# Degrees of two early row groups: part of each row sum moved from loaded adjacency rows to column sums of blocks already on chip

A Trainium2 kernel in raw Bass, reviewed for correctness before it was run.

## The reference

~~~python
import numpy as np
import jax
import jax.numpy as jnp
def _softmax(x, axis=-1):
    return jax.nn.softmax(x, axis=axis)
def _gelu(x):
    return jax.nn.gelu(x, approximate=True)
def _silu(x):
    return jax.nn.silu(x)
def _sigmoid(x):
    return jax.nn.sigmoid(x)
def _layernorm(x, axis=-1, eps=1e-05):
    m = jnp.mean(x, axis=axis, keepdims=True)
    v = jnp.var(x, axis=axis, keepdims=True)
    return (x - m) / jnp.sqrt(v + eps)
def _scatter_add(tgt, idx, src, axis=0):
    return tgt.at[idx].add(src)
def _segment_sum(src, seg, n):
    return jax.ops.segment_sum(src, seg, n)
kernel_name = 'mk_adj_resnorm_d1_adj_r2_9b4b28'
def setup_inputs(seed: int=0):
    np.random.seed(seed)
    _w = jnp.asarray
    def _rec_inputs():
        import jax
        import jax.numpy as jnp
        _gk = jax.random.key(seed)
        x = -0.0005207 + 1.001 * jax.random.normal(jax.random.fold_in(_gk, 1), (4096, 128), jnp.float32)
        _a = jax.random.bernoulli(jax.random.fold_in(_gk, 2), 0.000976562, (4096, 4096))
        _a = jnp.logical_or(_a, jnp.eye(4096, dtype=bool))
        _af = _a.astype(jnp.float32)
        _af = _af * jax.random.uniform(jax.random.fold_in(_gk, 3), (4096, 4096), jnp.float32, 0.05, 1)
        adj = _af
        return (x, adj)
    x, adj = _rec_inputs()
    def _L0_gnn_setup():
        import jax, jax.numpy as jnp
        import numpy as np
        N, IN_DIM, HID = (4096, 128, 128)
        def _gcn_layer(x, adj, W, b):
            d_inv_sqrt = (jnp.sum(adj, axis=1) + 1e-09) ** (-0.5)
            msg = d_inv_sqrt[:, None] * adj * d_inv_sqrt[None, :] @ x
            return jax.nn.relu(msg @ W + b)
        key = jax.random.key(seed)
        ks = jax.random.split(key, 9)
        feature_x = jax.random.normal(ks[0], (N, IN_DIM), dtype=jnp.float32)
        spatial_x = jax.random.normal(ks[1], (N, IN_DIM), dtype=jnp.float32)
        adj = jax.random.uniform(ks[2], (N, N), dtype=jnp.float32)
        s_in = 1.0 / np.sqrt(IN_DIM)
        s_hid = 1.0 / np.sqrt(2 * HID)
        W_f = jax.random.uniform(ks[3], (IN_DIM, HID), dtype=jnp.float32, minval=-s_in, maxval=s_in)
        b_f = jax.random.uniform(ks[4], (HID,), dtype=jnp.float32, minval=-s_in, maxval=s_in)
        W_s = jax.random.uniform(ks[5], (IN_DIM, HID), dtype=jnp.float32, minval=-s_in, maxval=s_in)
        b_s = jax.random.uniform(ks[6], (HID,), dtype=jnp.float32, minval=-s_in, maxval=s_in)
        W_att = jax.random.uniform(ks[7], (2 * HID, 1), dtype=jnp.float32, minval=-s_hid, maxval=s_hid)
        b_att = jax.random.uniform(ks[8], (1,), dtype=jnp.float32, minval=-s_hid, maxval=s_hid)
        return {'feature_x': feature_x, 'spatial_x': spatial_x, 'adj': adj, 'W_f': W_f, 'b_f': b_f, 'W_s': W_s, 'b_s': b_s, 'W_att': W_att, 'b_att': b_att}
    _L0_gnn_all = _L0_gnn_setup()
    _L0_gnn_in = {k: v for k, v in _L0_gnn_all.items() if k in ('spatial_x', 'W_f', 'b_f', 'W_s', 'b_s', 'W_att', 'b_att')}
    del _L0_gnn_all
    return {'x': x, 'adj': adj, 'L0_gnn_spatial_x': _L0_gnn_in['spatial_x'], 'L0_gnn_W_f': _L0_gnn_in['W_f'], 'L0_gnn_b_f': _L0_gnn_in['b_f'], 'L0_gnn_W_s': _L0_gnn_in['W_s'], 'L0_gnn_b_s': _L0_gnn_in['b_s'], 'L0_gnn_W_att': _L0_gnn_in['W_att'], 'L0_gnn_b_att': _L0_gnn_in['b_att']}
def reference(x, adj, L0_gnn_spatial_x, L0_gnn_W_f, L0_gnn_b_f, L0_gnn_W_s, L0_gnn_b_s, L0_gnn_W_att, L0_gnn_b_att):
    import jax
    import jax.numpy as jnp
    def _L0_gnn_ref(feature_x, spatial_x, adj, W_f, b_f, W_s, b_s, W_att, b_att):
        import jax, jax.numpy as jnp
        import numpy as np
        N, IN_DIM, HID = (4096, 128, 128)
        def _gcn_layer(x, adj, W, b):
            d_inv_sqrt = (jnp.sum(adj, axis=1) + 1e-09) ** (-0.5)
            msg = d_inv_sqrt[:, None] * adj * d_inv_sqrt[None, :] @ x
            return jax.nn.relu(msg @ W + b)
        H_f = _gcn_layer(feature_x, adj, W_f, b_f)
        H_s = _gcn_layer(spatial_x, adj, W_s, b_s)
        H_cat = jnp.concatenate([H_f, H_s], axis=1)
        attn = jax.nn.sigmoid(H_cat @ W_att + b_att)
        return attn * H_f + (1.0 - attn) * H_s
    x = _layernorm(x + _L0_gnn_ref(x, L0_gnn_spatial_x, adj, L0_gnn_W_f, L0_gnn_b_f, L0_gnn_W_s, L0_gnn_b_s, L0_gnn_W_att, L0_gnn_b_att), axis=-1)
    return x
_drawn_inputs = setup_inputs
def setup_inputs(seed=0):
    import zlib
    import numpy as np
    out = dict(_drawn_inputs(seed))
    spreads = {}
    factors = {'L0_gnn_b_f': 3.271, 'L0_gnn_b_s': 2.998, 'L0_gnn_W_att': 5.685}
    for name, (base, spread) in spreads.items():
        noise = np.random.default_rng([zlib.crc32(name.encode()), seed]).standard_normal(out[name].shape)
        drawn = base * np.exp(spread * noise) if base else spread * noise
        out[name] = jnp.asarray(drawn.astype(out[name].dtype))
    for name, factor in factors.items():
        out[name] = (out[name] * factor).astype(out[name].dtype)
    return out
~~~

## The kernel before

This version passed the check below.

~~~python
from contextlib import ExitStack
import concourse.bass as bass
from concourse import mybir
ALU = mybir.AluOpType
ACT = mybir.ActivationFunctionType
AX = mybir.AxisListType
F32 = mybir.dt.float32
F32R = mybir.dt.float32r
P = 128
IB = 512
GT = 4
RAWS = 3
SPLITS = 3
NATS = 3
YRING = 8
ROWS = 12
PIECED = 2
def plan(T):
    G = T // GT
    runs, items = [], []
    def spread(gs, tiles):
        new = [len(runs) + i for i in range(len(gs))]
        runs.extend((g, tiles, i) for i, g in enumerate(gs))
        items.extend([(e, t) for e in new] for t in tiles)
    def column(gs, tiles, pairs=4):
        new = [len(runs) + i for i in range(len(gs))]
        runs.extend((g, tiles, i % pairs) for i, g in enumerate(gs))
        blocks = [(e, t) for e in new for t in tiles]
        items.extend(blocks[i:i + 4] for i in range(0, len(blocks), 4))
    low_gs, high_gs = list(range(4)), list(range(4, G))
    for tiles in ([0, 1], [2, 3]):
        spread(low_gs, tiles)
        column(high_gs, tiles)
    for s in range(1, G - 2):
        tiles = list(range(s * GT, (s + 1) * GT))
        if s < G - 3:
            spread(low_gs, tiles)
            column(high_gs, tiles)
        else:
            column(high_gs[2:] + low_gs + high_gs[:2], tiles, 3)
    first = len(runs)
    s6, s7 = list(range((G - 2) * GT, (G - 1) * GT)), list(range((G - 1) * GT, T))
    runs.extend((g, s6 + s7, g % 3) for g in range(G))
    order = [(0, s6), (1, s6), (0, s7), (1, s7)] + [(g, s) for g in range(2, G) for s in (s6, s7)]
    items.extend([(first + g, t) for t in s] for g, s in order)
    return runs, items
def build(nc, At, adj, xs_in, W_f, W_s, b_f, b_s, W_att, b_att, out):
    N = adj.shape[0]
    F = W_f.shape[0]
    H = W_f.shape[1]
    H2 = 2 * H
    T = N // P
    G = T // GT
    assert F == P and H == P and T % GT == 0 and G == 8
    runs, items = plan(T)
    K = len(items)
    FINAL = K - 2 * G
    FIRST_LAST = len(runs) - G
    BLK = GT * IB
    assert K == T * G // GT
    def sweeps(k):
        order, i = [], 0
        while i < GT:
            n = i
            while n < GT and items[k][n][0] == items[k][i][0]:
                n += 1
            order += [(j, half) for half in range(2) for j in range(i, n)]
            i = n
        return order
    done_no, last_signal, end_item = {}, {}, {}
    for k in range(K):
        for j, half in sweeps(k):
            e, t = items[k][j]
            if t == runs[e][1][-1]:
                done_no[e, half] = len(done_no) + 1
                last_signal[k] = ("half", len(done_no))
                end_item[e] = k
        j, half = sweeps(k)[-1]
        e, t = items[k][j]
        if t != runs[e][1][-1]:
            last_signal[k] = ("early", 1 + sum(s == "early" for s, n in last_signal.values()))
    evac_order = sorted(range(len(runs)), key=lambda e: done_no[e, 0])
    evac_no = {e: i for i, e in enumerate(evac_order)}
    ends = [end_item[FIRST_LAST + g] for g in range(G)]
    def same_pair_before(e):
        return max((evac_no[d] for d in range(e) if runs[d][2] == runs[e][2]), default=None)
    def same_group_before(e):
        return max((evac_no[d] for d in range(e) if runs[d][0] == runs[e][0]), default=None)
    BY_COLUMN = [G - 2, G - 1]
    FULL = (G - 2) * GT
    OWN_COLUMNS = 2 * G
    parts = {k: [] for k in range(K)}
    for k, r in [(0, 0), (1, 1), (5, 3), (8, 4), (9, 5), (10, 6), (11, 7)]:
        parts[k] = [2 * r, 2 * r + 1]
    parts[3], parts[4] = [4], [5]
    for n, k in zip(range(16, 24), [13, 14, 15, 16, 16, 17, 17, 18]):
        parts[k].append(n)
    for n in range(24, 36):
        parts[n - 5].append(n)
    for n in range(36, 2 * FULL):
        parts[31 + (n - 36) * 8 // 11].append(n)
    for i in range(2 * GT):
        parts[FINAL - 8 + i * 6 // 8].append(2 * FULL + i)
    def tile_of(n):
        return n // 2 if n < 2 * FULL else FULL + n - 2 * FULL
    def last_part(r):
        return 2 * r + 1 if r < FULL else 2 * FULL + r - FULL
    def summed_blocks(k):
        return [j for j, (e, t) in enumerate(items[k])
                if OWN_COLUMNS <= k < FINAL and runs[e][0] in BY_COLUMN]
    def blocks_summed(k):
        return sum(len(summed_blocks(i)) for i in range(k + 1))
    SHARED = [0, 1, 3]
    X_AFTER = {6: 1, 12: 2, 20: 3, 28: 4, 36: 5, 39: 6, 43: 7}
    EVACUATE_FIRST = [k for k in range(K) if k < 2 * G or k in (17, 25, 33)]
    COLLECT = FINAL - 6
    def y_position(r):
        whole = next(k for k in range(K) if last_part(r) in parts[k])
        s = r // GT
        if s < 2:
            return whole
        free = (s - 1) * G + 2
        return max(whole, free) if r < FULL else max(whole, free, COLLECT + 4)
    y_at = {k: [] for k in range(K)}
    for r in range(T):
        y_at[y_position(r)].append(r)
    H_F, H_S, H_ALL = slice(0, H), slice(H, H2), slice(0, H2)
    DIF = slice(H2, H2 + F)
    L_MIX, L_JOIN, L_SQUARE, L_NORM = 4, 5, 6, 7
    TAIL = G - 1
    PAIRS = [range(u, u + 2) for u in range((G - 1) * GT, T, 2)]
    def group_at(k, lag):
        return next((g for g in range(G) if FINAL + (ends[g] - FINAL) + lag == k), None)
    At_v = At.rearrange("(k p c) -> k p c", p=P, c=BLK)
    adj_v = adj.rearrange("(r p) (h c) -> r h p c", p=P, h=2)
    adj_ends = adj.rearrange("(r p) (q c) -> r p q c", p=P, q=4)[:, :, 0::3, :]
    xs_v = xs_in.rearrange("(m p t f) -> m p t f", p=P, t=GT, f=H2)
    out_v = out.rearrange("(r p) f -> r p f", p=P)
    bf_v = b_f.rearrange("(a h) -> a h", a=1).to_broadcast([P, H])
    bs_v = b_s.rearrange("(a h) -> a h", a=1).to_broadcast([P, H])
    watt_v = W_att.rearrange("h a -> a h").to_broadcast([P, H2])
    batt_v = b_att.rearrange("(a h) -> a h", a=1).to_broadcast([P, 1])
    with ExitStack() as ctx:
        def sb(name, shape, dt=F32):
            return ctx.enter_context(nc.sbuf_tensor(name, shape, dt))
        def ps(name, shape, dt=F32):
            return ctx.enter_context(nc.psum_tensor(name, shape, dt))
        def sem(name):
            return ctx.enter_context(nc.semaphore(name))
        raw = sb("raw", [P, RAWS, BLK])
        nat = sb("nat", [P, NATS, N // 2])
        Ah = sb("Ah", [P, SPLITS, BLK], F32R)
        Al = sb("Al", [P, SPLITS, BLK], F32R)
        acc = sb("acc", [P, G, 2, IB])
        Yh = sb("Yh", [P, YRING, H2], F32R)
        Yl = sb("Yl", [P, YRING, H2], F32R)
        xs = sb("xs", [P, T, H2])
        rs = sb("rs", [P, T, 2])
        rs0 = sb("rs0", [P, 2, 5])
        S = sb("S", [P, len(BY_COLUMN), IB])
        ones = sb("ones", [P, 1])
        dg = sb("dg", [P, T])
        D = sb("D", [P, T])
        mhalf = sb("mhalf", [P, GT])
        epsc = sb("epsc", [P, GT])
        Wfs = sb("Wfs", [P, H2])
        bias = sb("bias", [P, H2])
        watt = sb("watt", [P, H2])
        batt = sb("batt", [P, 1])
        fin = sb("fin", [P, ROWS, H2 + F])
        lg = sb("lg", [P, T])
        att = sb("att", [P, T])
        st6 = sb("st6", [P, 6])
        mv = sb("mv", [P, T, 2])
        vare = sb("vare", [P, T])
        rstd = sb("rstd", [P, T])
        shift = sb("shift", [P, T])
        less = sb("less", [P, T])
        ysum = sb("ysum", [P, T])
        ysq = sb("ysq", [P, T])
        dsum = sb("dsum", [P, T - FULL])
        share = sb("share", [P, GT])
        zero = sb("zero", [P, GT])
        tiny = sb("tiny", [P, GT])
        sums = ps("sums", [P, 4, 2, IB])
        raw_in = [sem(f"raw_in{i}") for i in range(RAWS)]
        raw1_in = [sem(f"raw1_in{i}") for i in range(GT)]
        nat_in = [sem(f"nat_in{i}") for i in range(NATS)]
        x_first = sem("x_first")
        xs_sem = [sem(f"xs_in{i}") for i in range(G)]
        const_in = sem("const_in")
        pool_const = sem("pool_const")
        rs_act = sem("rs_act")
        rs_dve = sem("rs_dve")
        part_ok = sem("part_ok")
        block_sum_ok = sem("block_sum_ok")
        collected = sem("collected")
        column_ok = sem("column_ok")
        dg_ok = sem("dg_ok")
        D_ok = sem("D_ok")
        Yh_ok = sem("Yh_ok")
        Yl_ok = sem("Yl_ok")
        high_ok = sem("high_ok")
        low_ok = sem("low_ok")
        early_done = sem("early_done")
        half_done = sem("half_done")
        evac_ok = sem("evac_ok")
        w_ok = sem("w_ok")
        z_ok = sem("z_ok")
        relu_ok = sem("relu_ok")
        dif_ok = sem("dif_ok")
        res_ok = sem("res_ok")
        logit_ok = sem("logit_ok")
        ysq_ok = sem("ysq_ok")
        dsum_ok = sem("dsum_ok")
        gate_ok = sem("gate_ok")
        y_ok = sem("y_ok")
        stats_ok = sem("stats_ok")
        aggr_ok = sem("aggr_ok")
        vare_ok = sem("vare_ok")
        rstd_ok = sem("rstd_ok")
        less_ok = sem("less_ok")
        shift_ok = sem("shift_ok")
        norm_ok = sem("norm_ok")
        stored = sem("stored")
        block = ctx.enter_context(nc.Block())
        def item_done(eng, k):
            which, n = last_signal[k]
            eng.wait_ge(half_done if which == "half" else early_done, n)
        def raw_here(eng, k, piece):
            if k == 1:
                eng.wait_ge(raw1_in[piece], 16)
            else:
                slot = k % RAWS
                eng.wait_ge(raw_in[slot], 16 * (k // RAWS + (0 if slot == 1 else 1)))
        def pieces(k):
            return [(i, i + 1) for i in range(GT)] if k < PIECED else [(0, GT)]
        def nat_here(eng, n):
            eng.wait_ge(nat_in[n % NATS], 16 * (n // NATS + 1))
        def part_summed(eng, n):
            eng.wait_ge(rs_act, n + 1)
            if n in SHARED:
                eng.wait_ge(rs_dve, SHARED.index(n) + 1)
        @block.sync
        def _(sp):
            def load_item(k):
                if k >= RAWS:
                    sp.wait_ge(low_ok, GT * (k - RAWS + 1))
                    if summed_blocks(k - RAWS):
                        sp.wait_ge(block_sum_ok, blocks_summed(k - RAWS))
                if k == 1:
                    for i in range(GT):
                        sp.dma_start(raw[:, k, i * IB:(i + 1) * IB],
                                     At_v[k, :, i * IB:(i + 1) * IB]).then_inc(raw1_in[i], 16)
                else:
                    sp.dma_start(raw[:, k % RAWS, :], At_v[k]).then_inc(raw_in[k % RAWS], 16)
            def load_part(n):
                r = tile_of(n)
                if n >= NATS:
                    part_summed(sp, n - NATS)
                if r < FULL:
                    sp.dma_start(nat[:, n % NATS, :], adj_v[r, n % 2]).then_inc(nat_in[n % NATS], 16)
                else:
                    sp.dma_start(nat[:, n % NATS, :].rearrange("p (q c) -> p q c", q=2),
                                 adj_ends[r]).then_inc(nat_in[n % NATS], 16)
            def load_x(m):
                sp.dma_start(xs[:, m * GT:(m + 1) * GT, :], xs_v[m]).then_inc(xs_sem[m], 16)
            sp.dma_start(xs[:, 0:1, :], xs_v[0, :, 0:1, :]).then_inc(x_first, 16)
            for k in range(K):
                for n in parts[k]:
                    load_part(n)
                if k == 1:
                    sp.dma_start(xs[:, 1:GT, :], xs_v[0, :, 1:GT, :]).then_inc(xs_sem[0], 16)
                load_item(k)
                if k in X_AFTER:
                    load_x(X_AFTER[k])
                if k == 3 * G:
                    sp.dma_start(Wfs[:, 0:H], W_f).then_inc(const_in, 16)
                    sp.dma_start(Wfs[:, H:H2], W_s).then_inc(const_in, 16)
                    sp.dma_start(bias[:, 0:H], bf_v).then_inc(const_in, 16)
                    sp.dma_start(bias[:, H:H2], bs_v).then_inc(const_in, 16)
                    sp.dma_start(watt[:, :], watt_v).then_inc(const_in, 16)
                    sp.dma_start(batt[:, :], batt_v).then_inc(const_in, 16)
            for r in range(T):
                sp.wait_ge(norm_ok, r + 1)
                sp.dma_start(out_v[r], xs[:, r, 0:F]).then_inc(stored, 16)
            sp.wait_ge(stored, 16 * T)
        @block.tensor
        def _(pe):
            def block_of(k, j, half):
                e, t = items[k][j]
                g, tiles, pair = runs[e]
                first, last = t == tiles[0], t == tiles[-1]
                to = sums[:, pair, half, :]
                hs = slice(half * H, (half + 1) * H)
                cols = slice(j * IB, (j + 1) * IB)
                high, low = Ah[:, k % SPLITS, cols], Al[:, k % SPLITS, cols]
                pe.matmul(to, Yh[:, t % YRING, hs], high, start=first, stop=False)
                pe.matmul(to, Yl[:, t % YRING, hs], high, start=False, stop=False)
                mm = pe.matmul(to, Yh[:, t % YRING, hs], low, start=False, stop=last)
                if last:
                    mm.then_inc(half_done, 1)
                return mm
            def weigh(g):
                pe.wait_ge(evac_ok, 2 * (evac_no[FIRST_LAST + g] + 1))
                if g >= 1:
                    pe.wait_ge(z_ok, GT * g)
                for q in range(GT):
                    for half in range(2):
                        mm = pe.matmul(sums[:, 3, q // 2, (q % 2) * H2 + half * H:(q % 2) * H2 + (half + 1) * H],
                                       acc[:, g, half, q * P:(q + 1) * P],
                                       Wfs[:, half * H:(half + 1) * H], start=True, stop=True)
                    mm.then_inc(w_ok, 1)
            def collect():
                pe.wait_ge(block_sum_ok, blocks_summed(FINAL))
                pe.wait_ge(evac_ok, 2 * (max(evac_no[e] for e in range(FIRST_LAST) if runs[e][2] == 3) + 1))
                for i in range(len(BY_COLUMN)):
                    for q in range(GT):
                        c = i * GT + q
                        mm = pe.matmul(sums[:, 3, 0, c:c + 1], S[:, i, q * P:(q + 1) * P], ones[:, :],
                                       start=True, stop=True)
                mm.then_inc(collected, 1)
            started = set()
            for k in range(K):
                pe.wait_ge(Yl_ok, max(t for e, t in items[k]) + 1)
                if k == FINAL:
                    pe.wait_ge(const_in, 16 * 6)
                if k >= PIECED:
                    pe.wait_ge(low_ok, GT * (k + 1))
                due = group_at(k, 1)
                for step, (j, half) in enumerate(sweeps(k)):
                    if step == GT and due == TAIL - 1:
                        weigh(due)
                    if k < PIECED and half == 0:
                        pe.wait_ge(low_ok, GT * k + j + 1)
                    e = items[k][j][0]
                    if e not in started:
                        started.add(e)
                        if same_pair_before(e) is not None:
                            pe.wait_ge(evac_ok, 2 * (same_pair_before(e) + 1))
                    mm = block_of(k, j, half)
                if last_signal[k][0] == "early":
                    mm.then_inc(early_done, 1)
                if due is not None and due < TAIL - 1:
                    weigh(due)
                if k == COLLECT:
                    collect()
            weigh(TAIL)
        @block.vector
        def _(dve):
            def low(k):
                if k >= SPLITS:
                    item_done(dve, k - SPLITS)
                for a, b in pieces(k):
                    raw_here(dve, k, a)
                    dve.wait_ge(high_ok, GT * k + b)
                    dve.tensor_tensor(Al[:, k % SPLITS, a * IB:b * IB], raw[:, k % RAWS, a * IB:b * IB],
                                      Ah[:, k % SPLITS, a * IB:b * IB],
                                      ALU.subtract).then_inc(low_ok, b - a)
                    if k < PIECED and a == 0:
                        y_low(k)
            def y_low(r):
                dve.wait_ge(Yh_ok, r + 1)
                dve.wait_ge(D_ok, r + 1)
                if r >= YRING:
                    item_done(dve, 8 * (r // GT - 1) - 1)
                dve.scalar_tensor_tensor(out=Yl[:, r % YRING, :], in0=xs[:, r, :], scalar=D[:, r:r + 1],
                                         in1=Yh[:, r % YRING, :].bitcast(F32), op0=ALU.mult,
                                         op1=ALU.subtract).then_inc(Yl_ok, 1)
            def evacuate(e):
                g, tiles, pair = runs[e]
                for half in range(2):
                    dve.wait_ge(half_done, done_no[e, half])
                    if same_group_before(e) is None:
                        dve.tensor_copy(acc[:, g, half, :], sums[:, pair, half, :]).then_inc(evac_ok, 1)
                    else:
                        dve.wait_ge(evac_ok, 2 * same_group_before(e) + half + 1)
                        dve.tensor_tensor(acc[:, g, half, :], sums[:, pair, half, :], acc[:, g, half, :],
                                          ALU.add).then_inc(evac_ok, 1)
            def affine(r):
                q = r % GT
                dve.wait_ge(w_ok, 2 * (r // 2 + 1))
                if r == 0:
                    dve.wait_ge(const_in, 16 * 6)
                if r >= ROWS:
                    dve.wait_ge(y_ok, r - ROWS + 1)
                dve.scalar_tensor_tensor(out=fin[:, r % ROWS, H_ALL],
                                         in0=sums[:, 3, q // 2, (q % 2) * H2:(q % 2 + 1) * H2],
                                         scalar=D[:, r:r + 1], in1=bias[:, :], op0=ALU.mult,
                                         op1=ALU.add).then_inc(z_ok, 1)
            def logit(r):
                dve.wait_ge(relu_ok, r + 1)
                dve.wait_ge(dif_ok, r + 1)
                dve.wait_ge(res_ok, r + 1)
                dve.scalar_tensor_tensor(out=fin[:, r % ROWS, H_ALL], in0=fin[:, r % ROWS, H_ALL], scalar=0.0,
                                         in1=watt[:, :], op0=ALU.add, op1=ALU.mult,
                                         accum_out=lg[:, r:r + 1]).then_inc(logit_ok, 1)
            def join(r):
                dve.wait_ge(gate_ok, r + 1)
                dve.wait_ge(dif_ok, r + 1)
                dve.wait_ge(res_ok, r + 1)
                dve.scalar_tensor_tensor(out=xs[:, r, 0:F], in0=fin[:, r % ROWS, DIF], scalar=att[:, r:r + 1],
                                         in1=xs[:, r, 0:F], op0=ALU.mult, op1=ALU.add,
                                         accum_out=ysum[:, r:r + 1]).then_inc(y_ok, 1)
            def statistics(r):
                dve.wait_ge(y_ok, r + 1)
                if r > T - GT:
                    dve.wait_ge(aggr_ok, r - (T - GT))
                dve.bn_stats(st6[:, :], xs[:, r, 0:F]).then_inc(stats_ok, 1)
                dve.wait_ge(stats_ok, r - (T - GT) + 1)
                dve.bn_aggr(mv[:, r, :], st6[:, :]).then_inc(aggr_ok, 1)
            def of_group(g):
                return range(g * GT, (g + 1) * GT)
            def own_share(n):
                nat_here(dve, n)
                dve.tensor_reduce(rs0[:, 1, n:n + 1], nat[:, n % NATS, N // 4:N // 2], AX.X,
                                  ALU.add).then_inc(rs_dve, 1)
            own_share(0)
            own_share(1)
            evacuated = set()
            def evacuate_new(runs_ended):
                for e in runs_ended:
                    if e not in evacuated:
                        evacuated.add(e)
                        evacuate(e)
            for k in range(K):
                ended = [e for e in evac_order if end_item[e] == k - 2]
                evacuate_new(ended if k in EVACUATE_FIRST else ended[:1] if len(ended) == GT else [])
                if k == 1:
                    own_share(3)
                g = group_at(k, L_JOIN)
                if g is not None:
                    for r in of_group(g):
                        logit(r)
                low(k)
                for r in y_at[k]:
                    if r >= PIECED:
                        y_low(r)
                if g is not None:
                    for r in of_group(g):
                        join(r)
                g = group_at(k, L_MIX)
                if g is not None:
                    for r in of_group(g):
                        affine(r)
                evacuate_new(ended)
            for r in of_group(TAIL - 2):
                logit(r)
            for r in of_group(TAIL - 2):
                join(r)
            for r in of_group(TAIL - 1):
                affine(r)
            for r in of_group(TAIL - 1):
                logit(r)
            for r in of_group(TAIL - 1):
                join(r)
            evacuate(evac_order[-1])
            for r in of_group(TAIL):
                affine(r)
            for rows in PAIRS:
                for r in rows:
                    logit(r)
            for rows in PAIRS:
                for r in rows:
                    join(r)
                for r in rows:
                    statistics(r)
        @block.scalar
        def _(act):
            def high(k):
                if k >= SPLITS:
                    item_done(act, k - SPLITS)
                for a, b in pieces(k):
                    raw_here(act, k, a)
                    act.activation(Ah[:, k % SPLITS, a * IB:b * IB], raw[:, k % RAWS, a * IB:b * IB],
                                   ACT.Copy).then_inc(high_ok, b - a)
                    if k < PIECED and a == 0:
                        y_high(k)
            def row_sum(n):
                r = tile_of(n)
                nat_here(act, n)
                if n in SHARED:
                    act.activation(nat[:, n % NATS, 0:N // 4], nat[:, n % NATS, 0:N // 4], ACT.Copy,
                                   accum_out=rs0[:, 0, n:n + 1]).then_inc(rs_act, 1)
                else:
                    h = n % 2 if r < FULL else 0
                    act.activation(nat[:, n % NATS, :], nat[:, n % NATS, :], ACT.Copy,
                                   accum_out=rs[:, r, h:h + 1]).then_inc(rs_act, 1)
            def column_sums():
                act.wait_ge(collected, 1)
                act.activation(rs[:, FULL:T, 1], sums[:, 3, 0, 0:T - FULL], ACT.Copy).then_inc(column_ok, 1)
            def y_high(r):
                act.wait_ge(D_ok, r + 1)
                if r == 0:
                    act.wait_ge(x_first, 16)
                else:
                    act.wait_ge(xs_sem[r // GT], 16)
                if r >= YRING:
                    item_done(act, 8 * (r // GT - 1) - 1)
                act.activation(Yh[:, r % YRING, :], xs[:, r, :], ACT.Copy,
                               scale=D[:, r:r + 1]).then_inc(Yh_ok, 1)
            def relu(r):
                act.wait_ge(z_ok, r + 1)
                act.activation(fin[:, r % ROWS, H_ALL], fin[:, r % ROWS, H_ALL], ACT.Relu).then_inc(relu_ok, 1)
            def gate(rows):
                a, b = rows[0], rows[-1] + 1
                act.wait_ge(logit_ok, b)
                act.activation(att[:, a:b], lg[:, a:b], ACT.Sigmoid, bias=batt[:, :]).then_inc(gate_ok, b - a)
            def square(r):
                act.wait_ge(less_ok, r + 1)
                act.activation(fin[:, r % ROWS, H_F], xs[:, r, 0:F], ACT.Square, bias=less[:, r:r + 1],
                               accum_out=ysq[:, r:r + 1]).then_inc(ysq_ok, 1)
            def normalise(r):
                act.wait_ge(shift_ok, r + 1)
                act.activation(xs[:, r, 0:F], xs[:, r, 0:F], ACT.Identity,
                               bias=shift[:, r:r + 1], scale=rstd[:, r:r + 1]).then_inc(norm_ok, 1)
            def of_group(g):
                return range(g * GT, (g + 1) * GT)
            for k in range(K):
                for n in parts[k]:
                    row_sum(n)
                high(k)
                if k == COLLECT + 3:
                    column_sums()
                for r in y_at[k]:
                    if r >= PIECED:
                        y_high(r)
                if k == FINAL:
                    act.wait_ge(const_in, 16 * 6)
                g = group_at(k, L_JOIN)
                if g is not None:
                    gate(of_group(g))
                g = group_at(k, L_NORM)
                if g is not None:
                    for r in of_group(g):
                        normalise(r)
                g = group_at(k, L_SQUARE)
                if g is not None:
                    for r in of_group(g):
                        square(r)
                g = group_at(k, L_MIX)
                if g is not None:
                    for r in of_group(g):
                        relu(r)
            for r in of_group(TAIL - 3):
                normalise(r)
            gate(of_group(TAIL - 2))
            for r in of_group(TAIL - 1):
                relu(r)
            for r in of_group(TAIL - 2):
                square(r)
            gate(of_group(TAIL - 1))
            for r in of_group(TAIL - 2):
                normalise(r)
            for r in of_group(TAIL - 1):
                square(r)
            for r in of_group(TAIL):
                relu(r)
            for rows in PAIRS:
                gate(rows)
            for r in of_group(TAIL - 1):
                normalise(r)
            for r in of_group(TAIL):
                normalise(r)
        @block.gpsimd
        def _(pool):
            def degree(r):
                part_summed(pool, last_part(r))
                pool.tensor_scalar(dg[:, r:r + 1], rs[:, r, 0:1], rs[:, r, 1:2], 1e-9,
                                   ALU.add, ALU.add).then_inc(dg_ok, 1)
                pool.wait_ge(dg_ok, r + 1)
                pool.tensor_tensor(D[:, r:r + 1], dg[:, r:r + 1], mhalf[:, 0:1], ALU.pow).then_inc(D_ok, 1)
            def shared_degree(r):
                part_summed(pool, 2 * r)
                first = (rs0[:, 0, 0:1], rs0[:, 1, 0:1]) if r == 0 else (rs[:, 1, 0:1], zero[:, 0:1])
                pool.tensor_scalar(rs0[:, r, 4:5], first[0], first[1], 1e-9,
                                   ALU.add, ALU.add).then_inc(part_ok, 1)
                part_summed(pool, 2 * r + 1)
                pool.wait_ge(part_ok, r + 1)
                n = 2 * r + 1
                pool.tensor_scalar(dg[:, r:r + 1], rs0[:, 0, n:n + 1], rs0[:, 1, n:n + 1], rs0[:, r, 4:5],
                                   ALU.add, ALU.add).then_inc(dg_ok, 1)
                pool.wait_ge(dg_ok, r + 1)
                pool.tensor_tensor(D[:, r:r + 1], dg[:, r:r + 1], mhalf[:, 0:1], ALU.pow).then_inc(D_ok, 1)
            def last_degrees(rows):
                a, b = rows[0], rows[-1] + 1
                part_summed(pool, last_part(b - 1))
                pool.wait_ge(column_ok, 1)
                pool.tensor_tensor(dsum[:, a - FULL:b - FULL], rs[:, a:b, 0], rs[:, a:b, 1],
                                   ALU.add).then_inc(dsum_ok, b - a)
                pool.wait_ge(dsum_ok, b - FULL)
                pool.tensor_tensor(dg[:, a:b], dsum[:, a - FULL:b - FULL], tiny[:, 0:b - a],
                                   ALU.add).then_inc(dg_ok, b - a)
                pool.wait_ge(dg_ok, b)
                pool.tensor_tensor(D[:, a:b], dg[:, a:b], mhalf[:, 0:b - a], ALU.pow).then_inc(D_ok, b - a)
            def sum_block(k, j):
                g = runs[items[k][j][0]][0] - BY_COLUMN[0]
                n = blocks_summed(k - 1) + summed_blocks(k).index(j)
                raw_here(pool, k, j)
                if n >= 1:
                    pool.wait_ge(block_sum_ok, n)
                pool.tensor_tensor(S[:, g, :], S[:, g, :], raw[:, k % RAWS, j * IB:(j + 1) * IB],
                                   ALU.add).then_inc(block_sum_ok, 1)
            def mix(r):
                f = fin[:, r % ROWS, :]
                pool.wait_ge(relu_ok, r + 1)
                pool.tensor_tensor(f[:, DIF], f[:, H_F], f[:, H_S], ALU.subtract).then_inc(dif_ok, 1)
                pool.tensor_tensor(xs[:, r, 0:F], xs[:, r, 0:F], f[:, H_S], ALU.add).then_inc(res_ok, 1)
            def mean(rows):
                a, b = rows[0], rows[-1] + 1
                if a < T - GT:
                    pool.wait_ge(y_ok, b)
                    pool.tensor_tensor(less[:, a:b], ysum[:, a:b], share[:, 0:b - a], ALU.mult).then_inc(less_ok, b - a)
                else:
                    pool.wait_ge(aggr_ok, b - (T - GT))
                    pool.tensor_tensor(less[:, a:b], zero[:, 0:b - a], mv[:, a:b, 0],
                                       ALU.subtract).then_inc(less_ok, b - a)
            def deviation(rows):
                a, b = rows[0], rows[-1] + 1
                if a < T - GT:
                    pool.wait_ge(ysq_ok, b)
                    pool.tensor_scalar(vare[:, a:b], ysq[:, a:b], 1.0 / F, 1e-5, ALU.mult,
                                       ALU.add).then_inc(vare_ok, b - a)
                else:
                    pool.tensor_tensor(vare[:, a:b], mv[:, a:b, 1], epsc[:, 0:b - a], ALU.add).then_inc(vare_ok, b - a)
                pool.wait_ge(vare_ok, b)
                pool.tensor_tensor(rstd[:, a:b], vare[:, a:b], mhalf[:, 0:b - a], ALU.pow).then_inc(rstd_ok, b - a)
                pool.wait_ge(rstd_ok, b)
                pool.wait_ge(less_ok, b)
                pool.tensor_tensor(shift[:, a:b], less[:, a:b], rstd[:, a:b], ALU.mult).then_inc(shift_ok, b - a)
            pool.memset(mhalf[:, :], -0.5).then_inc(pool_const, 1)
            pool.memset(epsc[:, :], 1e-5).then_inc(pool_const, 1)
            pool.memset(zero[:, :], 0.0).then_inc(pool_const, 1)
            pool.memset(S[:, :, :], 0.0).then_inc(pool_const, 1)
            pool.memset(ones[:, :], 1.0).then_inc(pool_const, 1)
            pool.memset(tiny[:, :], 1e-9).then_inc(pool_const, 1)
            pool.memset(share[:, :], -1.0 / F).then_inc(pool_const, 1)
            pool.wait_ge(pool_const, 7)
            shared_degree(0)
            shared_degree(1)
            for k in range(2, FINAL):
                for r in range(2, FULL):
                    if last_part(r) in parts[k]:
                        degree(r)
                for j in summed_blocks(k):
                    sum_block(k, j)
            last_degrees(range(FULL, FULL + GT))
            last_degrees(range(FULL + GT, T))
            pool.wait_ge(const_in, 16 * 6)
            def of_group(g):
                return range(g * GT, (g + 1) * GT)
            for g in range(G):
                if g >= 1:
                    mean(of_group(g - 1))
                if g == TAIL:
                    deviation(of_group(g - 1))
                for r in of_group(g):
                    mix(r)
                if 1 <= g < TAIL:
                    deviation(of_group(g - 1))
            for rows in PAIRS:
                mean(rows)
                deviation(rows)
def kernel(**inputs):
    import numpy as np
    import concourse.bacc as bacc
    from concourse.bass_utils import run_bass_kernel_spmd
    nc = bacc.Bacc("TRN2", target_bir_lowering=False, num_devices=1)
    adj = np.ascontiguousarray(inputs["adj"])
    T = adj.shape[0] // P
    runs, items = plan(T)
    At = np.empty((len(items), P, GT, IB), adj.dtype)
    for k, blocks in enumerate(items):
        for j, (e, t) in enumerate(blocks):
            g = runs[e][0]
            At[k, :, j, :] = adj[g * IB:(g + 1) * IB, t * P:(t + 1) * P].T
    both = np.concatenate([inputs["x"], inputs["L0_gnn_spatial_x"]], axis=1)
    both = both.reshape(T // GT, GT, P, -1).transpose(0, 2, 1, 3)
    arrays = {"in_At": At.reshape(-1), "in_adj": adj, "in_xs": np.ascontiguousarray(both).reshape(-1)}
    for name in ["W_f", "W_s", "b_f", "b_s", "W_att", "b_att"]:
        arrays[f"in_{name}"] = np.ascontiguousarray(inputs[f"L0_gnn_{name}"])
    args = [nc.dram_tensor(name, a.shape, F32, kind="ExternalInput").ap() for name, a in arrays.items()]
    args.append(nc.dram_tensor("out", inputs["x"].shape, F32, kind="ExternalOutput").ap())
    build(nc, *args)
    return run_bass_kernel_spmd(nc, [arrays], core_ids=[0]).results[0]["out"]
~~~

## The change

The rows of groups 1 and 2 no longer reload every adjacency column to get their degree. GpSimd adds up the transposed blocks that cover columns `t < g * GT` as they pass through `raw`. TensorE reduces the sum over partitions with a ones vector into a borrowed PSUM bank, and VectorE moves the result to `early` with the 1e-9 folded in. Only the remaining columns come by DMA in two shorter halves, which saves HBM traffic near the start. The two planes of `S` are used again later for the last two groups, so each plane now begins with a copy in place of a memset.

~~~diff
--- before.py
+++ after.py
@@ -88,8 +88,10 @@
         return max((evac_no[d] for d in range(e) if runs[d][0] == runs[e][0]), default=None)
     BY_COLUMN = [G - 2, G - 1]
     FULL = (G - 2) * GT
     OWN_COLUMNS = 2 * G
+    EARLY_SUMS = {1: 6, 2: 12}
+    PLANE = {1: 0, 2: 1, G - 2: 0, G - 1: 1}
     parts = {k: [] for k in range(K)}
     for k, r in [(0, 0), (1, 1), (5, 3), (8, 4), (9, 5), (10, 6), (11, 7)]:
         parts[k] = [2 * r, 2 * r + 1]
     parts[3], parts[4] = [4], [5]
@@ -106,11 +108,21 @@
     def last_part(r):
         return 2 * r + 1 if r < FULL else 2 * FULL + r - FULL
     def summed_blocks(k):
         return [j for j, (e, t) in enumerate(items[k])
-                if OWN_COLUMNS <= k < FINAL and runs[e][0] in BY_COLUMN]
+                if (OWN_COLUMNS <= k < FINAL and runs[e][0] in BY_COLUMN)
+                or (runs[e][0] in EARLY_SUMS and t < runs[e][0] * GT)]
     def blocks_summed(k):
         return sum(len(summed_blocks(i)) for i in range(k + 1))
+    def first_of_plane(k, j):
+        g = runs[items[k][j][0]][0]
+        return (k, j) == next((i, b) for i in range(K) for b in summed_blocks(i) if runs[items[i][b][0]][0] == g)
+    def last_summed(g):
+        return max(i for i in range(FINAL) for b in summed_blocks(i) if runs[items[i][b][0]][0] == g)
+    def own_columns(n):
+        g = tile_of(n) // GT
+        width = (N - g * IB) // 2
+        return g * IB + n % 2 * width, g * IB + (n % 2 + 1) * width
     SHARED = [0, 1, 3]
     X_AFTER = {6: 1, 12: 2, 20: 3, 28: 4, 36: 5, 39: 6, 43: 7}
     EVACUATE_FIRST = [k for k in range(K) if k < 2 * G or k in (17, 25, 33)]
     COLLECT = FINAL - 6
@@ -119,8 +131,10 @@
         s = r // GT
         if s < 2:
             return whole
         free = (s - 1) * G + 2
+        if s in EARLY_SUMS:
+            return max(whole, free, EARLY_SUMS[s] + 2)
         return max(whole, free) if r < FULL else max(whole, free, COLLECT + 4)
     y_at = {k: [] for k in range(K)}
     for r in range(T):
         y_at[y_position(r)].append(r)
@@ -178,8 +192,9 @@
         less = sb("less", [P, T])
         ysum = sb("ysum", [P, T])
         ysq = sb("ysq", [P, T])
         dsum = sb("dsum", [P, T - FULL])
+        early = sb("early", [P, 3 * GT])
         share = sb("share", [P, GT])
         zero = sb("zero", [P, GT])
         tiny = sb("tiny", [P, GT])
         sums = ps("sums", [P, 4, 2, IB])
@@ -195,8 +210,10 @@
         part_ok = sem("part_ok")
         block_sum_ok = sem("block_sum_ok")
         collected = sem("collected")
         column_ok = sem("column_ok")
+        early_collected = sem("early_collected")
+        early_ok = sem("early_ok")
         dg_ok = sem("dg_ok")
         D_ok = sem("D_ok")
         Yh_ok = sem("Yh_ok")
         Yl_ok = sem("Yl_ok")
@@ -257,9 +274,13 @@
             def load_part(n):
                 r = tile_of(n)
                 if n >= NATS:
                     part_summed(sp, n - NATS)
-                if r < FULL:
+                if r // GT in EARLY_SUMS:
+                    a, b = own_columns(n)
+                    sp.dma_start(nat[:, n % NATS, 0:b - a],
+                                 adj[r * P:(r + 1) * P, a:b]).then_inc(nat_in[n % NATS], 16)
+                elif r < FULL:
                     sp.dma_start(nat[:, n % NATS, :], adj_v[r, n % 2]).then_inc(nat_in[n % NATS], 16)
                 else:
                     sp.dma_start(nat[:, n % NATS, :].rearrange("p (q c) -> p q c", q=2),
                                  adj_ends[r]).then_inc(nat_in[n % NATS], 16)
@@ -319,8 +340,16 @@
                         c = i * GT + q
                         mm = pe.matmul(sums[:, 3, 0, c:c + 1], S[:, i, q * P:(q + 1) * P], ones[:, :],
                                        start=True, stop=True)
                 mm.then_inc(collected, 1)
+            def collect_early(g, k):
+                pe.wait_ge(block_sum_ok, blocks_summed(last_summed(g)))
+                pe.wait_ge(evac_ok, 2 * (max(evac_no[e] for e in range(len(runs))
+                                             if runs[e][2] == 3 and end_item[e] <= k) + 1))
+                for q in range(GT):
+                    mm = pe.matmul(sums[:, 3, 0, q:q + 1], S[:, PLANE[g], q * P:(q + 1) * P], ones[:, :],
+                                   start=True, stop=True)
+                mm.then_inc(early_collected, 1)
             started = set()
             for k in range(K):
                 pe.wait_ge(Yl_ok, max(t for e, t in items[k]) + 1)
                 if k == FINAL:
@@ -337,13 +366,19 @@
                     if e not in started:
                         started.add(e)
                         if same_pair_before(e) is not None:
                             pe.wait_ge(evac_ok, 2 * (same_pair_before(e) + 1))
+                        taken = [g for g in EARLY_SUMS if EARLY_SUMS[g] < k]
+                        if runs[e][2] == 3 and taken:
+                            pe.wait_ge(early_ok, taken[-1])
                     mm = block_of(k, j, half)
                 if last_signal[k][0] == "early":
                     mm.then_inc(early_done, 1)
                 if due is not None and due < TAIL - 1:
                     weigh(due)
+                for g in EARLY_SUMS:
+                    if k == EARLY_SUMS[g]:
+                        collect_early(g, k)
                 if k == COLLECT:
                     collect()
             weigh(TAIL)
         @block.vector
@@ -410,12 +445,17 @@
                 dve.wait_ge(stats_ok, r - (T - GT) + 1)
                 dve.bn_aggr(mv[:, r, :], st6[:, :]).then_inc(aggr_ok, 1)
             def of_group(g):
                 return range(g * GT, (g + 1) * GT)
+            def early_sums(g):
+                dve.wait_ge(early_collected, g)
+                dve.tensor_tensor(early[:, g * GT:(g + 1) * GT], sums[:, 3, 0, 0:GT], tiny[:, :],
+                                  ALU.add).then_inc(early_ok, 1)
             def own_share(n):
                 nat_here(dve, n)
                 dve.tensor_reduce(rs0[:, 1, n:n + 1], nat[:, n % NATS, N // 4:N // 2], AX.X,
                                   ALU.add).then_inc(rs_dve, 1)
+            dve.wait_ge(pool_const, 6)
             own_share(0)
             own_share(1)
             evacuated = set()
             def evacuate_new(runs_ended):
@@ -427,8 +467,11 @@
                 ended = [e for e in evac_order if end_item[e] == k - 2]
                 evacuate_new(ended if k in EVACUATE_FIRST else ended[:1] if len(ended) == GT else [])
                 if k == 1:
                     own_share(3)
+                for g in EARLY_SUMS:
+                    if k == EARLY_SUMS[g] + 2:
+                        early_sums(g)
                 g = group_at(k, L_JOIN)
                 if g is not None:
                     for r in of_group(g):
                         logit(r)
@@ -483,9 +526,10 @@
                     act.activation(nat[:, n % NATS, 0:N // 4], nat[:, n % NATS, 0:N // 4], ACT.Copy,
                                    accum_out=rs0[:, 0, n:n + 1]).then_inc(rs_act, 1)
                 else:
                     h = n % 2 if r < FULL else 0
-                    act.activation(nat[:, n % NATS, :], nat[:, n % NATS, :], ACT.Copy,
+                    a, b = own_columns(n) if r // GT in EARLY_SUMS else (0, N // 2)
+                    act.activation(nat[:, n % NATS, 0:b - a], nat[:, n % NATS, 0:b - a], ACT.Copy,
                                    accum_out=rs[:, r, h:h + 1]).then_inc(rs_act, 1)
             def column_sums():
                 act.wait_ge(collected, 1)
                 act.activation(rs[:, FULL:T, 1], sums[:, 3, 0, 0:T - FULL], ACT.Copy).then_inc(column_ok, 1)
@@ -564,10 +608,13 @@
                 normalise(r)
         @block.gpsimd
         def _(pool):
             def degree(r):
+                if r // GT in EARLY_SUMS:
+                    pool.wait_ge(early_ok, r // GT)
                 part_summed(pool, last_part(r))
-                pool.tensor_scalar(dg[:, r:r + 1], rs[:, r, 0:1], rs[:, r, 1:2], 1e-9,
+                third = early[:, r:r + 1] if r // GT in EARLY_SUMS else 1e-9
+                pool.tensor_scalar(dg[:, r:r + 1], rs[:, r, 0:1], rs[:, r, 1:2], third,
                                    ALU.add, ALU.add).then_inc(dg_ok, 1)
                 pool.wait_ge(dg_ok, r + 1)
                 pool.tensor_tensor(D[:, r:r + 1], dg[:, r:r + 1], mhalf[:, 0:1], ALU.pow).then_inc(D_ok, 1)
             def shared_degree(r):
@@ -593,15 +640,19 @@
                                    ALU.add).then_inc(dg_ok, b - a)
                 pool.wait_ge(dg_ok, b)
                 pool.tensor_tensor(D[:, a:b], dg[:, a:b], mhalf[:, 0:b - a], ALU.pow).then_inc(D_ok, b - a)
             def sum_block(k, j):
-                g = runs[items[k][j][0]][0] - BY_COLUMN[0]
+                g = runs[items[k][j][0]][0]
                 n = blocks_summed(k - 1) + summed_blocks(k).index(j)
                 raw_here(pool, k, j)
-                if n >= 1:
+                if first_of_plane(k, j):
+                    if g in BY_COLUMN:
+                        pool.wait_ge(early_collected, PLANE[g] + 1)
+                    pool.tensor_copy(S[:, PLANE[g], :], raw[:, k % RAWS, j * IB:(j + 1) * IB]).then_inc(block_sum_ok, 1)
+                else:
                     pool.wait_ge(block_sum_ok, n)
-                pool.tensor_tensor(S[:, g, :], S[:, g, :], raw[:, k % RAWS, j * IB:(j + 1) * IB],
-                                   ALU.add).then_inc(block_sum_ok, 1)
+                    pool.tensor_tensor(S[:, PLANE[g], :], S[:, PLANE[g], :], raw[:, k % RAWS, j * IB:(j + 1) * IB],
+                                       ALU.add).then_inc(block_sum_ok, 1)
             def mix(r):
                 f = fin[:, r % ROWS, :]
                 pool.wait_ge(relu_ok, r + 1)
                 pool.tensor_tensor(f[:, DIF], f[:, H_F], f[:, H_S], ALU.subtract).then_inc(dif_ok, 1)
@@ -630,15 +681,16 @@
                 pool.tensor_tensor(shift[:, a:b], less[:, a:b], rstd[:, a:b], ALU.mult).then_inc(shift_ok, b - a)
             pool.memset(mhalf[:, :], -0.5).then_inc(pool_const, 1)
             pool.memset(epsc[:, :], 1e-5).then_inc(pool_const, 1)
             pool.memset(zero[:, :], 0.0).then_inc(pool_const, 1)
-            pool.memset(S[:, :, :], 0.0).then_inc(pool_const, 1)
             pool.memset(ones[:, :], 1.0).then_inc(pool_const, 1)
             pool.memset(tiny[:, :], 1e-9).then_inc(pool_const, 1)
             pool.memset(share[:, :], -1.0 / F).then_inc(pool_const, 1)
-            pool.wait_ge(pool_const, 7)
-            shared_degree(0)
-            shared_degree(1)
+            pool.wait_ge(pool_const, 6)
+            for r in range(PIECED):
+                shared_degree(r)
+                for j in summed_blocks(r):
+                    sum_block(r, j)
             for k in range(2, FINAL):
                 for r in range(2, FULL):
                     if last_part(r) in parts[k]:
                         degree(r)
~~~

## The check

The check is the build for the chip, then a run in the instruction-level simulator with its race detector on. The run must end, and the outputs must be finite and agree with the reference within bounds. The ways it can end:

A. it passes
B. a data race: two accesses to the same memory (SBUF, PSUM or DRAM) that nothing orders, a PSUM bank conflict among them
C. a semaphore race: a wait that different increments can meet, or an increment or clear that is not ordered with a wait and can change what the wait sees
D. deadlock or hang: instructions wait on each other for ever, whether the build finds the cycle, the simulator stops, or the run times out
E. NaN or inf turns up in an output or on the way
F. wrong values: finite, but they differ from the reference by more than the check allows
G. a read of memory that was never written or still holds another tile's data, or an access out of bounds
H. the build refuses the kernel: no space, an operand or instruction that the hardware rules do not allow, or a check of the builder such as low-precision accumulation
I. the chip stops the program with an error

## The review, before the run

**Item numbering.** T=32, G=8, K=64, FINAL=48.
- Group 1 with t<4 is j=1 of items 0, 1, 4, 5. Group 2 with t<8 is j=2 of items 0, 1, 4, 5, 8–11.
- `blocks_summed` is 2, 4, 6, 8 after items 0, 1, 4, 5, and 12 after item 11. It is 44 after item 41, the value `collect` waits for.
- Pool emits items 0 and 1 in the `range(PIECED)` loop and the rest in `range(2, FINAL)`. No block is lost or doubled.

**Coverage of columns.** `own_columns` gives 512–2304 and 2304–4096 for group 1, and 1024–2560 and 2560–4096 for group 2. The blocks supply 0–511 and 0–1023. The DMA and the activation both use width `b - a`, so no stale part of `nat` is read. `early[:, g*GT+q]` matches tile r. It already includes `tiny`, so dropping the 1e-9 immediate is right.

**`raw` reuse.** `load_item(k)` waits for `blocks_summed(k - RAWS)` whenever that item had summed blocks. `raw_here` on Pool gives `raw_in[0]`≥16 for item 0, `raw1_in[j]` for item 1, `raw_in[1]`≥16 for item 4 and `raw_in[2]`≥32 for item 5. All are correct.

**`S` without a memset.**
- `first_of_plane` is true at (0,1), (0,2), (22,0) and (23,0). Each writes a whole plane before any add.
- Later adds wait `block_sum_ok` ≥ n. Item 1 waits for 2, which needs both unchained copies.
- Reuse by groups 6 and 7 waits `early_collected` ≥ 1 or 2. TensorE signals that after its last read, and it had itself waited for 8 or 12 sums. Both the read and the earlier writes are therefore ordered.
- TensorE's read of plane 0 and Pool's writes of plane 1 are disjoint.

**PSUM bank (pair 3, half 0).**
- At item 6 the finished pair-3 runs are 3, 7 and 11, so the wait is `evac_ok` ≥ 24. At item 12 it is run 19, so ≥ 40. Run 15 starts in item 7 and run 23 in item 15, so no open accumulation group is overwritten.
- `taken` makes runs 15 and 19 wait `early_ok` ≥ 1 and run 23 wait ≥ 2, so VectorE has read the bank before the next write.
- Each column is its own start/stop matmul, as in `collect`. All 128 partitions are written before the read.

**Deadlock, the least trusted place.**
- TensorE at the end of item 6 needs the evacuation at the head of VectorE trip 7. That needs `low(6)`, which of TensorE's items needs only item 3 done.
- `early_sums(1)` sits in VectorE trip 8 before `low(8)` and `y_low(4)`. It follows the evacuation of runs 12 and 13, which end in item 6. It needs nothing from item 7.
- TensorE's stall at run 15 in item 7 therefore clears.
- Pool's `degree(4)` waits `early_ok` ≥ 1. Sums 7 and 8, which `collect_early(1)` needs, come earlier in Pool's program.
- At item 12, `collect_early(2)` needs the sum from item 11. That sits behind `degree(7)`, which needs only `early_ok` ≥ 1. The evacuation of run 19 heads trip 13, and `early_sums(2)` is in trip 14 before `y_low(8)`.
- `y_at` puts tile 4 at item 8 and tile 8 at item 14, each behind its early sum. No cycle was found.

**Constants.** Six memsets remain, and both waits on `pool_const` ask for 6. VectorE's new wait covers `tiny`. `ones` reaches TensorE through Pool's own wait and then `block_sum_ok`.

**Semaphores.** `early_ok` is raised only by VectorE and `early_collected` only by TensorE. `block_sum_ok` is raised only by Pool, in program order.

**Build.** `early` adds 48 bytes per partition to about 203 KiB, under the roughly 208 KiB usable on the Trainium skill's SBUF page. The three-operand Pool `tensor_scalar` form is already used in `shared_degree`. VectorE takes one PSUM input.

**Numerics.** The fp32 sums are only reassociated.

Chances: A 89, B 3, C 2, D 3, E 0.5, F 1, G 0.5, H 1, I 0.
Forecast: A

## The result

The version passed the check. It also gave the right result on a Trainium2 chip.

## An earlier try

An earlier version of this change deadlocked:

~~~text
DeadlockException: Deadlock detected!
simulate(): machine quiescent with 5 timeline(s) still parked — deadlock:
  core 0 I-141: parked on SemWait { wait: SyncWait { sync_type: semaphore, id: 121, ant_name: Some("rs_act"), wait_mode: sem_ge_imm, wait_value: Some(19), wait_reg: None }, receive_overhead_ns: 0 }
  core 0 I-2453: parked on SemWait { wait: SyncWait { sync_type: semaphore, id: 131, ant_name: Some("Yh_ok"), wait_mode: sem_ge_imm, wait_value: Some(9), wait_reg: None }, receive_overhead_ns: 11 }
  core 0 I-3481: parked on SemWait { wait: SyncWait { sync_type: semaphore, id: 130, ant_name: Some("D_ok"), wait_mode: sem_ge_imm, wait_value: Some(9), wait_reg: None }, receive_overhead_ns: 4 }
  core 0 I-4092: parked on SemWait { wait: SyncWait { sync_type: semaphore, id: 128, ant_name: Some("early_ok"), wait_mode: sem_ge_imm, wait_value: Some(2), wait_reg: None }, receive_overhead_ns: 8 }
  core 0 I-822: parked on SemWait { wait: SyncWait { sync_type: semaphore, id: 134, ant_name: Some("low_ok"), wait_mode: sem_ge_imm, wait_value: Some(64), wait_reg: None }, receive_overhead_ns: 12 }
  Core 0: ACT waits for PL, PL waits for DVE, DVE waits for ACT.
[cut]
~~~

From that version to this one:

~~~diff
--- before.py
+++ after.py
@@ -89,7 +89,7 @@
     BY_COLUMN = [G - 2, G - 1]
     FULL = (G - 2) * GT
     OWN_COLUMNS = 2 * G
-    EARLY_SUMS = {1: 6, 2: 13}
+    EARLY_SUMS = {1: 6, 2: 12}
     PLANE = {1: 0, 2: 1, G - 2: 0, G - 1: 1}
     parts = {k: [] for k in range(K)}
     for k, r in [(0, 0), (1, 1), (5, 3), (8, 4), (9, 5), (10, 6), (11, 7)]:
@@ -132,6 +132,8 @@
         if s < 2:
             return whole
         free = (s - 1) * G + 2
+        if s in EARLY_SUMS:
+            return max(whole, free, EARLY_SUMS[s] + 2)
         return max(whole, free) if r < FULL else max(whole, free, COLLECT + 4)
     y_at = {k: [] for k in range(K)}
     for r in range(T):
~~~

## Which parts matter

Each of these was run through the same check:

- the change without its part at lines 597 to 640 (from `g = runs[items[k][j][0]][0] - BY_COLUMN[0]`) of the kernel before: was refused by the build ("IndexError: index -5 for dimension 1 is out of range [0, 2) for [128, 2, 512]. Note bass does not support negative indexing. /   line 731, in kernel: build(nc, *args) /   line 609, in build: @block.gpsimd")

## Why

**Order inside VectorE's program, shown by the earlier try.** That try had `EARLY_SUMS = {1: 6, 2: 13}`.
- Part 17, the second half of tile 8, is in `parts[14]`, so tile 8 had its place at trip 14 (`free` is 10).
- The branch `if k == EARLY_SUMS[g] + 2:` put `early_sums(2)` in VectorE trip 15.
- In VectorE's program the waiter, `y_low(8)` in trip 14, therefore stood before the holder, `early_sums(2)`.
- `y_low(8)` waits for `Yh_ok` 9. `y_high(8)` on ScalarE waits for `D_ok` 9. `degree(8)` on GpSimd waits for `early_ok` 2, which only `early_sums(2)` raises.

These three are among the five printed waits, and the tool closes the circle: "ACT waits for PL, PL waits for DVE, DVE waits for ACT." TensorE was parked at `low_ok` 64, the wait of item 15, so it was already past `collect_early(2)` at the end of item 13. The column sums were ready; VectorE had not reached the instruction that takes them.

With 12, `early_sums(2)` moves to trip 14. There the loop over `EARLY_SUMS` stands before `low(k)` and before the loop over `y_at[k]`, so the holder now precedes the waiter. Group 1 has the same shape: `early_sums(1)` and `y_low(4)` are both in trip 8. The margin is zero trips for both.

The new `return max(whole, free, EARLY_SUMS[s] + 2)` changes no position at these values. Tile 4 stays at 8 and tile 8 at 14, and the later tiles of both groups lie at or beyond those. The move from 13 to 12 alone breaks the printed cycle. With 13 the new line would have moved tile 8 to trip 15; that pairing was not run.

**The borrowed PSUM bank.** `collect_early` writes `sums[:, 3, 0, q:q + 1]` with `start=True`.
- It first waits for the evacuation of every pair-3 run that has ended: `evac_ok` 24 after item 6, 40 after item 12.
- The next pair-3 runs, 15 in item 7 and 23 in item 15, wait through `pe.wait_ge(early_ok, taken[-1])`.

Without that wait, run 15's first matmul could overwrite the sums before VectorE reads them (not run).

**Reuse of the `S` planes.** Each plane starts with `tensor_copy` at `first_of_plane`. For groups 6 and 7, `pool.wait_ge(early_collected, PLANE[g] + 1)` holds the copy until TensorE has read the plane. Later adds wait for `block_sum_ok` ≥ n. In this schedule that wait looks redundant. Before item 22 GpSimd has already waited for `early_ok` 1 in `degree(4)` and 2 in `degree(8)`, and VectorE raises each after its own wait on `early_collected`. Removing it was not run.

**Plane index.** The run with old lines 597 to 640 kept was refused with "index -5". That is group 1 minus `BY_COLUMN[0]`, or 1 − 6. So the old offset cannot index the planes for the new groups. The refusal came before any simulation and says nothing about the waits in that part.

**Coverage.** Group 1 loads columns 512–4095 and takes 0–511 from blocks; group 2 loads 1024–4095 and takes 0–1023. A wrong `width` would skip or repeat columns and give a wrong degree (not run). The passing comparison supports the split.

**Constants.** Six memsets meet waits for 6. VectorE's `dve.wait_ge(pool_const, 6)` looks redundant for `tiny`: GpSimd waits for all six before any sum, and `early_collected` follows those sums. Removing it was not run.

**Not settled.** No run removed the `taken` wait, GpSimd's `early_collected` wait or the evacuation wait one at a time. That run 15's `taken` wait and the evacuation waits are needed, and that GpSimd's `early_collected` wait is not, rests on reading the code. No time was shown, so whether the shorter loads save time is not shown either.

## On a chip

The version also gave the right result on a Trainium2 chip. The Trainium skill's PSUM page says accesses close to a bank collision can return wrong data even without the error, so the assurance for the borrowed bank rests on the `evac_ok`, `early_collected` and `early_ok` waits in the code more than on one right run. Speed on the chip is left open, since nothing shown gives a time.

## The review in hindsight

The forecast of A was right. The deciding step was the line "`early_sums(2)` is in trip 14 before `y_low(8)`", together with "`y_at` puts tile 4 at item 8 and tile 8 at item 14, each behind its early sum." For tile 8 that is the ordering that the earlier try had reversed, and the review had marked deadlock as the least trusted place.

One step was loose: "`degree(7)`, which needs only `early_ok` ≥ 1". The function also calls `part_summed(pool, last_part(r))`, which for tile 7 means `rs_act` ≥ 16. ScalarE does that sum at the head of its trip 11, so the conclusion stands, but the wait should have been listed before "No cycle was found".

The review also did not say that both groups have no trip to spare, nor that the new `return` in `y_position` leaves every position unchanged at these values.

## What to carry to other kernels

When a new result is made on one engine and comes back to that engine through others, find the producer and the consumer in that engine's own program order and check that the producer stands first. One step in a schedule constant, 13 against 12 here, can reverse the two. If they share a trip, check the order of statements within the trip. When an index table replaces an offset, check every caller: the old offset gave −5 for group 1 and the build refused it.
